# A change to a kernel

A Trainium2 kernel in Tile. Each change is traced through the code before it is run; then its result is given, and at the end why.

## The inputs

From the reference program:

~~~python
kernel_name = 'mk_decoder_preln_d1_seqx_r4_0c82c5'
~~~

The reference program's inputs, by name, type and shape:

~~~text
x: float32 [16, 128, 256]
ctx_1024: float32 [16, 128, 256]
mask_1x1xSxS2_bk0: bool [1, 1, 128, 128]
L0_attn_W_Q: float32 [16, 64, 256]
L0_attn_b_Q: float32 [16, 64]
L0_attn_W_K: float32 [16, 64, 256]
L0_attn_b_K: float32 [16, 64]
L0_attn_W_V: float32 [16, 64, 256]
L0_attn_b_V: float32 [16, 64]
L0_attn_W_O: float32 [16, 256, 64]
L0_attn_b_O: float32 [256]
L0_xattn_Wq: float32 [256, 256]
L0_xattn_bq: float32 [256]
L0_xattn_Wk: float32 [256, 256]
L0_xattn_bk: float32 [256]
L0_xattn_Wv: float32 [256, 256]
L0_xattn_bv: float32 [256]
L0_xattn_Wo: float32 [256, 256]
L0_xattn_bo: float32 [256]
L0_ffn_gate_w: float32 [8, 256]
L0_ffn_gate_b: float32 [8]
L0_ffn_rms_w: float32 [8]
L0_ffn_w1: float32 [8, 256, 512]
L0_ffn_b1: float32 [8, 512]
L0_ffn_w2: float32 [8, 512, 256]
L0_ffn_b2: float32 [8, 256]
~~~

## The kernel

This version passes the check below. Parts that the changes do not touch are left out, as marked.

~~~python
import heapq
import itertools
import math
from contextlib import ExitStack
import concourse.bass as bass
import concourse.tile as tile
from concourse import mybir
from concourse.masks import make_identity
from concourse._compat import with_exitstack
F32 = mybir.dt.float32
U8 = mybir.dt.uint8
I32 = mybir.dt.int32
AF = mybir.ActivationFunctionType
ALU = mybir.AluOpType
AX = mybir.AxisListType
P = 128
B, T, D = 16, 128, 256
NT = B * T
KD = D // P
H1, DH1 = 16, 64
HD1 = H1 * DH1
C1 = HD1 // P
H2, DH2 = 16, 16
C2 = 2
VW = 272
E, F = 8, 512
NF = E * F // P
GB = 2
NG = B // GB
GT = GB * T
NP = NF // 2
MT = 512
HT = MT // 2
LN_EPS = 1e-5
RMS_EPS = 2.0 ** -23
GATE_EPS = 1e-6
MASKED = -1e9
BQ1, BK1, BV1 = 0, 8, 16
BQ2, BK2, BV2 = 24, 28, 32
B1, B2 = 34, 66
NCOL = 82
BO1, BO2, GTB, RMS = 0, 256, 512, 520
NROW = 528
SLOT = 28.2
DUE = dict(
    S0=0.0, S1=1.0, max0=1.2, LNx=2.0, cvr=2.22, max1=2.34, LNxc=2.42, ex0a=2.72, T2b1=3.09,
    T2b2=3.53, T2b1e=3.72, q0=3.96, cvre=4.09, T2b2e=4.32, ex0b=4.44, r0a=4.92, mul0a=5.2,
    T2a1=5.7, ex1a=5.81, q0e=5.9, T2a2=6.14, r0b=6.5, k0=6.57, T2a1e=6.63, mul0b=6.78, ex1b=7.19,
    T2a2e=7.23, r1a=7.83, mul1a=8.11, CQ=8.31, ke0=8.56, r1b=8.76, mul1b=9.13, v0=9.18, q2T=9.38,
    xn1=10.44, T1a1=10.9, ab1=11.04, ve0=11.1, T1a2=11.34, T1a1e=11.54, T1b1=11.77, T1a2e=12.14,
    T1b2=12.21, LN1=12.64, T1b1e=12.74, LN1c=13.06, CS=13.08, T1b2e=13.34, msk0=14.23, SVa=14.25,
    SVb=15.15, atT0=15.42, msk1=16.02, CV=16.15, q1=17.2, atT1=17.21, at2T=17.81, cmax0=18.15,
    LN3=18.94, SO=19.16, q1e=19.29, LN3c=19.36, cex0a=19.66, cmax1=19.89, cex0b=21.03,
    cr0a=21.36, cmul0a=22.23, cex1a=22.4, cr0b=22.6, CO=22.61, xsSO=22.81, bn=23.22,
    cmul0b=23.25, v1=23.47, xsCO=23.72, cex1b=23.78, cr1a=24.06, bn3=24.19, cmul1a=24.34,
    root=24.79, k1=25.19, ve1=25.39, ke1=27.13, cr1b=27.14, ck=27.19, xn=27.27,
    cmul1b=27.42, xn3=27.77, cke=28.26, ab2=28.44, early0=6.65, early1=6.7, early=7.9,
    cross=13.9, st0=14.3, st1=14.8, st2=15.6, st3=16.2, st4=17.4, st5=17.9, st6=18.4, st7=18.9,
    st8=20.0, st9=20.5, st10=21.0, st11=21.5, late=31.7,
)
FIRST_DUE = dict(
    fk0=-11.4, fq0=-9.5, fk0e=-9.4, fq0e=-7.7, fk1=-7.2, norm1=-7.0, S0=-5.4, fk1e=-5.3, fq1=-4.4,
    max0=-4.0, ex0a=-2.7, fLN=-2.65, fq1e=-2.6, fv0=-2.3, fLNc=-1.4, r0a=-1.32, ex0b=-1.3,
    mul0a=-1.2, S1=-0.6, fv0e=0.1, r0b=0.15, mul0b=0.2, max1=0.4, fv1=0.41, ex1a=1.65, fv1e=3.0,
    r1a=3.1, mul1a=3.2, ex1b=3.6, cvre=5.0, r1b=5.1, mul1b=5.2, fab0=5.5, fab1=6.5,
)
PRE_STEPS = ("q0", "k0", "v0", "q1", "v1", "k1")
LATE_STATS = tuple(f"st{n}" for n in range(B - 4))
# ... lines 69 to 89 left out
):
# ... lines 91 to 102 left out
    const = ctx.enter_context(tc.tile_pool(name="const", bufs=1))
    small = ctx.enter_context(tc.tile_pool(name="small", bufs=6))
# ... lines 105 to 107 left out
    wx_p = both.enter_context(tc.tile_pool(name="w_cross", bufs=1))
    work = both.enter_context(tc.tile_pool(name="work", bufs=2))
    ps_mm = both.enter_context(
        tc.tile_pool(name="ps_mm", bufs=4, space=bass.MemoryType.PSUM, side="right")
    )
    ps_sc = scores.enter_context(tc.tile_pool(name="ps_sc", bufs=2, space=bass.MemoryType.PSUM))
    keep = ctx.enter_context(tc.tile_pool(name="keep", bufs=1, side="right"))
    we1 = ctx.enter_context(tc.tile_pool(name="w_experts1", bufs=1, side="right"))
    wp = alone.enter_context(tc.tile_pool(name="w_self", bufs=1, side="right"))
    ap = alone.enter_context(tc.tile_pool(name="a_self", bufs=2, side="right"))
    def psum_sc(name):
        return ps_sc.tile([P, 2, 512], F32, tag="sc", name=name)
    def psum_mm(name):
        return ps_mm.tile([P, 512], F32, tag="mm", name=name)
    ident = const.tile([P, P], F32, tag="ident", name="ident")
    make_identity(nc, ident)
    zeros = work.tile([P, T], F32, tag="xnT2", name="zeros")
    nc.vector.memset(zeros, 0.0)
    mm = psum_mm("mm_0")
    for n in range(11):
        nc.tensor.matmul(mm[:, :T], zeros, zeros, start=True, stop=True)
    xs = const.tile([P, B, D], F32, tag="xs", name="xs")
    wq = keep.tile([P, KD, HD1], F32, tag="k0", name="wq")
    wk = keep.tile([P, KD, HD1], F32, tag="k1", name="wk")
    wv = keep.tile([P, KD, HD1], F32, tag="k2", name="wv")
    wo = wp.tile([P, C1, D], F32, tag="wo", name="wo")
    colv = const.tile([P, NCOL], F32, tag="colv", name="colv")
    rowv = const.tile([P, NROW], F32, tag="rowv", name="rowv")
    msk = const.tile([P, T], U8, tag="msk", name="msk")
    def load_tokens(b0, n=2):
        nc.sync.dma_start(
            out=xs[:, b0 : b0 + n, :], in_=x[b0 : b0 + n].rearrange("b t d -> t b d")
        )
# ... lines 141 to 152 left out
    bqk2 = const.tile([P, 2, C2], F32, tag="bqk2", name="bqk2")
    for n, c0 in enumerate((BQ2, BK2)):
# ... lines 155 to 163 left out
    def context(g):
        c = work.tile([P, KD, GT], F32, tag="ctx", name=f"ctx{g}")
        nc.sync.dma_start(out=c, in_=ctxT[g])
        return c
    contexts = {0: context(0)}
    wx = wx_p.tile([P, 2, KD, D], F32, tag="wx", name="wx")
    wx_vo = wx_p.tile([P, 2, KD, D], F32, tag="wx_vo", name="wx_vo")
# ... lines 171 to 179 left out
    wgt = const.tile([P, KD, 32], F32, tag="wgt", name="wgt")
    nc.gpsimd.memset(wgt, 0.0)
    nc.sync.dma_start(out=wgt[:, :, :E], in_=wg)
    for b0 in range(4, B, 4):
# ... lines 184 to 186 left out
    QN = 4
    w1q, w2q = [None] * QN, [None] * QN
    def load_w1(i, pool):
        w = pool.tile([P, KD, E * F // QN], F32, tag=f"w1_{i}", name=f"w1_{i}")
        nc.sync.dma_start(out=w, in_=w1[:, :, i * E * F // QN : (i + 1) * E * F // QN])
        w1q[i] = w.rearrange("p k (q i c) -> p i k q c", i=2, c=P)
    def load_w2(i, pool):
        w = pool.tile([P, NF // QN, D], F32, tag=f"w2_{i}", name=f"w2_{i}")
        nc.sync.dma_start(out=w, in_=w2[:, NF // QN * i : NF // QN * (i + 1), :])
        w2q[i] = w.rearrange("p (q j) (i c) -> p i j q c", j=2, c=P)
    for i in range(2):
        load_w1(i, we1)
    bk1 = const.tile([P, C1], F32, tag="bk1", name="bk1")
    xnT = const.tile([P, KD, NT], F32, tag="xnT", name="xnT")
    lg = const.tile([P, B, E], F32, tag="lg", name="lg")
    gn = const.tile([P, B], F32, tag="gn", name="gn")
    b2 = const.tile([P, KD], F32, tag="b2", name="b2")
    def col(c, n=1):
        return colv[:, c : c + n]
    def urgent():
        return tc.high_priority()
    events = []
    now = [None]
    def at(name, f, *a):
        if now[0] is None:
            f(*a)
        else:
            heapq.heappush(events, (when(name), next(count), now[0], f, a))
    def due(name, f, *a):
        if now[0] is None:
            with urgent():
                f(*a)
        else:
            at(name, f, *a)
    def when(name):
        s = now[0]
        return s * SLOT + (FIRST_DUE[name] if s == 0 and name in FIRST_DUE else DUE[name])
    count = itertools.count()
    def run_slots(n):
        for s in range(n):
            now[0] = s
            slot(s)
        while events:
            _, _, now[0], f, a = heapq.heappop(events)
            f(*a)
        now[0] = None
    def inverse_root(v, n):
        y = small.tile([P, n], F32, tag=f"root{n}", name="root", bufs=6)
        t = small.tile([P, n], F32, tag=f"root_t{n}", name="root_t", bufs=2)
# ... lines 236 to 250 left out
    def variances(n):
        return small.tile([P, n, 2], F32, tag=f"mv{n}", name="mv")
    def statistics(mv, b):
        st = small.tile([P, 6], F32, tag="st", name="st")
        nc.vector.bn_stats(st, xs[:, b, :])
        nc.vector.bn_aggr(mv, st)
    def inverse_deviations(mv, bs):
        n = len(bs)
        v = small.tile([P, n], F32, tag=f"var{n}", name="var")
        nc.vector.tensor_scalar_add(v, mv[:, :, 1], LN_EPS)
        r = inverse_root(v, n)
        return {b: (mv[:, i, 0:1], r[:, i : i + 1]) for i, b in enumerate(bs)}
    def deviations(bs):
        mv = variances(len(bs))
        for i, b in enumerate(bs):
            statistics(mv[:, i, :], b)
        return inverse_deviations(mv, bs)
    def normalize(b, mean, r):
        xn = work.tile([P, D], F32, tag="xn", name="xn", bufs=6)
        nc.vector.tensor_scalar(xn, xs[:, b, :], mean, r, ALU.subtract, ALU.mult)
        return xn
    def transpose_tokens(xns, dst, name, copy=nc.scalar.copy):
        n = len(xns)
        tr = psum_mm("tr_x")[:, : KD * n * T].rearrange("p (k i t) -> p k i t", k=KD, i=n)
        for i, xn in enumerate(xns):
            for k in range(KD):
                nc.tensor.transpose(tr[:, k, i, :], xn[:, k * P : (k + 1) * P], ident)
        due(name, copy, dst, tr)
    def add_bias(b, r0):
        nc.gpsimd.tensor_add(xs[:, b, :], xs[:, b, :], rowv[:, r0 : r0 + D])
    def softmax(sc, x, h):
        w = {}
        def largest():
            w["pr"] = work.tile([P, 8, T], F32, tag=f"{x}pr", name=f"{x}pr")
            w["nmax"] = small.tile([P, 8], F32, tag="nmax", name="nmax")
            nc.vector.tensor_reduce(w["nmax"], sc, AX.X, ALU.max, negate=True)
        def exponentials(n):
            sums = w["sums", n] = small.tile([P, 4], F32, tag="sums", name="sums", bufs=8)
            for j in range(4):
                i = 4 * n + j
                nc.scalar.activation(
                    w["pr"][:, i, :],
                    sc[:, i, :],
                    AF.Exp,
                    bias=w["nmax"][:, i : i + 1],
                    scale=1.0,
                    accum_out=sums[:, j : j + 1],
                )
        def inverted(n):
            w["rinv", n] = small.tile([P, 4], F32, tag="rinv", name="rinv", bufs=8)
            nc.vector.reciprocal(w["rinv", n], w["sums", n])
        def normalized(n):
            four = w["pr"][:, 4 * n : 4 * n + 4]
            nc.gpsimd.tensor_tensor(
                four, four, w["rinv", n].unsqueeze(2).broadcast_to([P, 4, T]), ALU.mult
            )
# ... lines 307 to 312 left out
    def transposed(w, prT, n, name):
        tr = psum_mm("tr_p").rearrange("p (j t) -> p j t", j=4)
        for j in range(4):
            nc.tensor.transpose(tr[:, j, :], w["pr"][:, 4 * n + j, :], ident)
        due(name, nc.vector.tensor_copy, prT[:, 4 * n : 4 * n + 4, :], tr)
    entry = {}
    def self_norm(b):
        entry["xn1", b] = normalize(b, *first[b])
    def self_norm_transposed(b, name="LN1c"):
        xnT1 = ap.tile([P, KD, 1, T], F32, tag="xnT1", name="xnT1")
        transpose_tokens([entry.pop(("xn1", b))], xnT1, name)
        entry["xnT1", b] = xnT1
    def project(b, w, n, tag):
        mm = psum_mm("mm_qk").rearrange("p (c t) -> p c t", c=4)
        if n == 0:
            entry[tag, b] = ap.tile([P, C1, T], F32, tag=tag, name=tag)
        xnT1 = entry["xnT1", b]
        for i in range(4):
            c = 4 * n + i
            for k in range(KD):
                nc.tensor.matmul(
                    mm[:, i, :],
                    w[:, k, c * P : (c + 1) * P],
                    xnT1[:, k, 0, :],
                    start=(k == 0),
                    stop=(k == KD - 1),
                )
        return entry[tag, b], mm
    def queries(b, n, name="q{}e"):
        qT, mm = project(b, wq, n, "qT")
        due(
            name.format(n),
            nc.vector.tensor_tensor,
            qT[:, 4 * n : 4 * n + 4, :],
            mm,
            col(BQ1 + 4 * n, 4).unsqueeze(2).broadcast_to([P, 4, T]),
            ALU.add,
        )
    def keys(b, n, name="ke{}"):
        kT, mm = project(b, wk, n, "kT")
        def out():
            for i in range(4):
                c = 4 * n + i
                nc.scalar.activation(
                    kT[:, c, :], mm[:, i, :], AF.Identity,
                    bias=bk1[:, c : c + 1], scale=DH1 ** -0.5,
                )
        due(name.format(n), out)
    def values(b, n, name="ve{}"):
        mm = psum_mm("mm_v")
        if n == 0:
            entry["v", b] = ap.tile([P, HD1], F32, tag="v", name="v")
        f = slice(n * 512, (n + 1) * 512)
        for k in range(KD):
            nc.tensor.matmul(
                mm,
                entry["xnT1", b][:, k, 0, :],
                wv[:, k, f],
                start=(k == 0),
                stop=(k == KD - 1),
            )
        due(name.format(n), nc.scalar.copy, entry["v", b][:, f], mm)
    def self_scores(b, half):
        qT, kT = entry["qT", b], entry["kT", b]
        sc = psum_sc("sc1")
        for c in range(4):
            for j in range(2):
                r = slice(j * DH1, (j + 1) * DH1)
                nc.tensor.matmul(
                    sc[:, j, c * T : (c + 1) * T],
                    qT[r, 4 * half + c, :],
                    kT[r, 4 * half + c, :],
                    start=True,
                    stop=True,
                )
        entry["pr", b, half] = softmax(sc.rearrange("p j (c t) -> p (j c) t", c=4), "", half)
    def self_transposed(b, half, n):
        if n == 0:
            entry["prT", b, half] = work.tile([P, 8, T], F32, tag="prT", name="prT")
        transposed(entry["pr", b, half], entry["prT", b, half], n, f"T1{'ab'[half]}{n + 1}e")
    def self_values(b, half):
        if half == 0:
            entry["atT", b] = work.tile([P, C1, T], F32, tag="atT", name="atT")
        v, atT, prT = entry["v", b], entry["atT", b], entry["prT", b, half]
# ... lines 397 to 415 left out
    def self_output(b):
        atT = entry.pop(("atT", b))
        mm = psum_mm("mm_o")
        for c in range(C1):
            nc.tensor.matmul(
                mm[:, :D], atT[:, c, :], wo[:, c, :], start=(c == 0), stop=(c == C1 - 1)
            )
        due("xsSO", nc.vector.tensor_tensor, xs[:, b, :], mm[:, :D], xs[:, b, :], ALU.add)
    def cross_norm(b):
        xnT2 = work.tile([P, KD, 1, T], F32, tag="xnT2", name="xnT2")
        transpose_tokens([entry.pop(("xn", b))], xnT2, "LNxc")
        entry["xnT2", b] = xnT2
    def cross_keys(b):
        kT = work.tile([P, C2, 2, T], F32, tag="k2T", name="k2T")
        g, i = b // GB, b % GB
        mm = psum_mm("mm_k2")[:, : C2 * T].rearrange("p (m t) -> p m t", m=C2)
# ... lines 432 to 440 left out
        def out():
            for m in range(C2):
                for e in range(2):
                    nc.scalar.activation(
                        kT[:, m, e, :],
                        mm[:, m, :],
                        AF.Identity,
                        bias=bkp[:, e, m : m + 1],
                        scale=par[:, e : e + 1],
                    )
# ... lines 451 to 456 left out
        mm = psum_mm("mm_v2")
# ... lines 458 to 473 left out
    def cross_queries(b):
        xnT2 = entry.pop(("xnT2", b))
        qT = work.tile([P, C2, T], F32, tag="q2T", name="q2T")
        mm = psum_mm("mm_q2")[:, : C2 * T].rearrange("p (m t) -> p m t", m=C2)
# ... lines 478 to 493 left out
        qT, kT = entry.pop(("q2T", b)), entry.pop(("k2T", b))
# ... lines 495 to 509 left out
    def cross_softmax(b):
        for h, sc in enumerate(entry.pop(("sc2", b))):
            sc = sc.rearrange("p r (c t) -> p (r c) t", c=4)
            at(
                f"msk{h}",
                nc.vector.copy_predicated,
                sc,
                hidden_keys.unsqueeze(1).broadcast_to([P, 8, T]),
                masked.unsqueeze(2).broadcast_to([P, 8, T]),
            )
            entry["cpr", b, h] = softmax(sc, "c", h)
    def cross_transposed(b, half, n):
        if n == 0:
            entry["cprT", b, half] = work.tile([P, 8, T], F32, tag="cprT", name="cprT")
        transposed(entry["cpr", b, half], entry["cprT", b, half], n, f"T2{'ab'[half]}{n + 1}e")
    def cross_values(b):
        v = v2s[b // GB % 2]
        prT = [entry.pop(("cprT", b, n)) for n in range(2)]
# ... lines 528 to 540 left out
        atT = work.tile([P, C2, T], F32, tag="at2T", name="at2T")
# ... lines 542 to 547 left out
    def cross_output(b):
        atT = entry.pop(("at2T", b))
        mm = psum_mm("mm_o2")
        for k in range(KD):
            nc.tensor.matmul(
                mm[:, :D], atT[:, k, :], wx_vo[:, 1, k, :], start=(k == 0), stop=(k == KD - 1)
            )
        due("xsCO", nc.vector.tensor_tensor, xs[:, b, :], mm[:, :D], xs[:, b, :], ALU.add)
    def normalize_outputs(b1, b2):
        bs = [b for b in (b1, b2) if b is not None]
        w = {}
        def stats(i):
            if not w:
                w["mv"] = variances(len(bs))
            statistics(w["mv"][:, i, :], bs[i])
        def roots():
            w["found"] = inverse_deviations(w["mv"], bs)
        def normal(key, b):
            entry[key, b] = normalize(b, *w["found"][b])
# ... lines 567 to 574 left out
        if b2 is not None:
            at("xn3", normal, "xn3", b2)
    def expert_norm(b, copy=nc.scalar.copy):
        transpose_tokens(
            [entry.pop(("xn3", b))],
            xnT[:, :, b * T : (b + 1) * T].rearrange("p k (i t) -> p k i t", i=1),
            "LN3c",
            copy,
        )
    def gate_logits():
        mm = ps_h.tile([P, MT], F32, tag="hb", name="mm_g")
# ... lines 586 to 595 left out
        lgT = yp.tile([P, MT], F32, tag="yT", name="lgT")
        nc.scalar.copy(lgT, mm)
        return lgT
    def gate_transposed(lgT):
        tr = ps_h.tile([P, 4, P], F32, tag="hb", name="tr_g")
        for i in range(4):
            nc.tensor.transpose(tr[:, i, :], lgT[:, i * T : (i + 1) * T], ident)
        nc.vector.tensor_tensor(
            lg.rearrange("p (r i) e -> p i r e", i=4),
            tr.rearrange("p i (r w) -> p i r w", w=32)[:, :, :, :E],
            rowv[:, GTB : GTB + E].unsqueeze(1).unsqueeze(1).broadcast_to([P, 4, 4, E]),
            ALU.add,
        )
    def gates():
        def each(t):
            return t.unsqueeze(2).broadcast_to([P, B, E])
        sq = small.tile([P, B, E], F32, tag="sq", name="sq", bufs=1)
        nc.vector.tensor_mul(sq, lg, lg)
        ms = small.tile([P, B], F32, tag="ms", name="ms", bufs=1)
# ... lines 615 to 621 left out
        gmax = small.tile([P, B], F32, tag="gmax", name="gmax", bufs=1)
# ... lines 623 to 629 left out
        gsum = small.tile([P, B], F32, tag="gsum", name="gsum", bufs=1)
        nc.vector.tensor_reduce(gsum, lg, AX.X, ALU.add)
        nc.vector.reciprocal(gn, gsum)
        ge = small.tile([P, B], F32, tag="ge", name="ge", bufs=1)
# ... lines 634 to 636 left out
    PRE = 8
    pre = {}
    def pre_hidden(n, copy, name=None):
        p, i = n // 2, n % 2
        if n % 4 == 0:
            two = keep.tile([P, 2, 2, MT], F32, tag=f"k{(n // 4 + 3) % 4}", name="pre")
            pre[p], pre[p + 1] = two[:, 0], two[:, 1]
        mm = psum_mm("mm_h")
# ... lines 645 to 653 left out
    def slot(s):
        for half in range(2):
# ... lines 656 to 670 left out
        if s >= 2:
            at("CV", cross_values, s - 2)
            at("CO", cross_output, s - 2)
        if s >= 3:
            at("LN3", expert_norm, s - 3)
        if s + 2 < B:
            at("xn1", self_norm, s + 2)
            at("ab1", add_bias, s + 2, BO1)
            at("LN1", self_norm_transposed, s + 2)
        if s + 1 < B:
            for n in range(2):
                at(f"q{n}", queries, s + 1, n)
                at(f"k{n}", keys, s + 1, n)
                at(f"v{n}", values, s + 1, n)
        else:
            for n, name in enumerate(PRE_STEPS):
                copy = nc.vector.tensor_copy if name[0] == "q" else nc.scalar.copy
                out = f"q{name[1]}e" if name[0] == "q" else f"{name[0]}e{name[1]}"
                at(name, pre_hidden, n, copy, out)
        if s == 0:
            for n in range(2):
                at(f"fk{n}", keys, 0, n, "fk{}e")
                at(f"fq{n}", queries, 0, n, "fq{}e")
                at(f"fv{n}", values, 0, n, "fv{}e")
                at(f"fab{n}", add_bias, n, BO1)
            def second():
                first.update(deviations([1]))
                self_norm(1)
            at("norm1", second)
            at("fLN", self_norm_transposed, 1, "fLNc")
            mv2 = variances(2)
            for i in range(2):
                at(f"early{i}", statistics, mv2[:, i, :], 2 + i)
            at("early", lambda: first.update(inverse_deviations(mv2, [2, 3])))
            at("cross", for_cross)
            mv = variances(B - 4)
            for i, name in enumerate(LATE_STATS):
                at(name, statistics, mv[:, i, :], 4 + i)
            def rest():
                first.update(inverse_deviations(mv, list(range(4, B))))
            at("late", rest)
    v2s = []
    for i in range(2):
        v2 = wx_p.tile([P, GB, 2 * VW], F32, tag=f"v2_{i}", name=f"v2_{i}")
        nc.gpsimd.memset(v2, 0.0)
        v2s.append(v2)
    first = deviations([0])
    self_norm(0)
    self_norm_transposed(0)
    nc.vector.tensor_scalar_mul(bk1, colv[:, BK1 : BK1 + C1], DH1 ** -0.5)
    hidden_keys = const.tile([P, T], U8, tag="hidden_keys", name="hidden_keys")
    masked = const.tile([P, 1], F32, tag="masked", name="masked")
    par = const.tile([P, 2], F32, tag="par", name="par")
    bkp = const.tile([P, 2, C2], F32, tag="bkp", name="bkp")
# ... lines 725 to 740 left out
    we = ctx.enter_context(
        tc.tile_pool(name="w_experts", bufs=1, side="right", reuse_waits="tile")
# ... lines 743 to 747 left out
    ORDER = (2, 3, 4, 8, 1, 7, 5, 6)
    def sums():
        return [ps_y.tile([P, 2, HT], F32, tag=f"y{n}", name=f"y{n}") for n in range(4)], set()
    def cleared(bank, begun):
        new = bank not in begun
        begun.add(bank)
        return new
    def hidden_late(p):
        for i in range(2):
            h = pre[p][:, i]
            nc.scalar.activation(h, h, AF.Gelu, bias=col(B1 + 2 * p + i))
    def summed_plain(k, p, sums):
        ys, begun = sums
        for j in range(2):
            nc.tensor.matmul(
                ys[k].rearrange("p n t -> p (n t)"),
                w2q[p // (NP // QN)][:, k, j, p % (NP // QN)],
                pre[p][:, j],
                start=cleared(k, begun),
                stop=False,
                skip_group_check=True,
            )
    with tc.manual_schedule(
        engines={mybir.EngineType.PE, mybir.EngineType.Activation}
    ):
# ... lines 773 to 801 left out
        ps_y = ctx.enter_context(
            tc.tile_pool(name="ps_y", bufs=1, space=bass.MemoryType.PSUM, reuse_waits="tile")
        )
        ys = sums()
        def late(p):
            hidden_late(p)
            for k in range(KD):
                summed_plain(k, p, ys)
# ... lines 810 to 824 left out
    we2 = ctx.enter_context(
        tc.tile_pool(name="w_experts2", bufs=1, side="right", reuse_waits="tile")
    )
    load_w2(QN - 1, we2)
    cp = ctx.enter_context(tc.tile_pool(name="w_sums", bufs=1, reuse_waits="tile"))
    hp = ctx.enter_context(tc.tile_pool(name="hidden", bufs=2, reuse_waits="tile"))
    rp = ctx.enter_context(tc.tile_pool(name="right", bufs=2, reuse_waits="tile"))
    yp = ctx.enter_context(tc.tile_pool(name="y", bufs=1, reuse_waits="tile"))
    ps_h = ctx.enter_context(
        tc.tile_pool(name="ps_h", bufs=1, space=bass.MemoryType.PSUM, reuse_waits="tile")
    )
    def combined(w, pool, name):
        a = [[w[:, i, j] for j in range(2)] for i in range(2)]
        more = pool.tile([P, 3, NP // QN, P], F32, tag=name, name=name)
        s1, s2, s4 = (more[:, n] for n in range(3))
        nc.vector.tensor_add(s1, a[1][0], a[1][1])
        nc.vector.tensor_sub(s2, s1, a[0][0])
        nc.vector.tensor_sub(s4, a[0][1], s2)
        nc.vector.tensor_sub(a[1][0], a[0][0], a[1][0])
        return [a[0][0], a[0][1], s4, a[1][1], s1, s2, a[1][0]]
    def right(t, b11, b12, b21, b22):
        t1, t2, t3, t4 = (t[:, n] for n in range(4))
        nc.vector.tensor_sub(t1, b12, b11)
        nc.vector.tensor_sub(t3, b22, b12)
        nc.vector.tensor_sub(t2, b22, t1)
        nc.vector.tensor_sub(t4, b21, t2)
        return [b11, b21, b22, t4, t1, t2, t3]
    def token_factors(m):
        t = rp.tile([P, 4, HT], F32, tag="xt", name="xt")
        x4 = [[xnT[:, k, m * MT + n * HT : m * MT + (n + 1) * HT] for n in range(2)] for k in range(2)]
        return right(t, x4[0][0], x4[0][1], x4[1][0], x4[1][1])
    def product(out, left, rights, n, p, **flags):
        q = NP // QN
        nc.tensor.matmul(out, left[p // q][n - 1][:, p % q], rights[n - 1], **flags)
    def hidden_first(p, xr):
        a, b, e, f = (
            ps_h.tile([P, MT], F32, tag=f"h{n}", name=f"h{n}")[:, :HT] for n in "abef"
# ... lines 862 to 867 left out
        u = hp.tile([P, 4, HT], F32, tag="u", name="u")
# ... lines 869 to 873 left out
    def hidden_last(p, xr, first):
        a, e, f, u = first
        add = dict(start=False, stop=True, skip_group_check=True)
# ... lines 877 to 879 left out
        h = hp.tile([P, 2, 2, HT], F32, tag="h", name="h")
        c = hp.tile([P, 2, HT], F32, tag="c", name="c")
# ... lines 882 to 887 left out
        t = hp.tile([P, 4, HT], F32, tag="t", name="t")
        return right(t, h[:, 0, 0], h[:, 0, 1], h[:, 1, 0], h[:, 1, 1])
    def summed(ns, p, hr, sums):
        ys, begun = sums
        for n in ns:
            i = ORDER.index(n)
            product(
                ys[i // 2][:, i % 2], left2, hr, n, p,
                start=cleared(i // 2, begun), stop=(p == NP - 1), skip_group_check=True,
            )
    def emptied(sums, plain):
        y0, y1, y2, y3 = sums[0]
        yT = yp.tile([P, KD, MT], F32, tag="yT", name="yT")
        u = rp.tile([P, 4, HT], F32, tag="xt", name="yu")
# ... lines 902 to 913 left out
        def plus(y, other):
            nc.vector.tensor_add(y, y, other)
# ... lines 916 to 929 left out
    def summed_last(p, hr, sums):
        ys = {n: sums[0][i // 2][:, i % 2] for i, n in enumerate(ORDER)}
        yT = yp.tile([P, KD, MT], F32, tag="yT", name="yT")
        u = hp.tile([P, 4, HT], F32, tag="u", name="yu")
        def plus(out, k, y, other):
            nc.vector.scalar_tensor_tensor(out, y, b2[:, k : k + 1], other, ALU.add, ALU.add)
        def completed(*ns):
            summed(ns, p, hr, sums)
# ... lines 938 to 952 left out
    def finished(m, yT):
        def rest(i, bank):
            tr = ps_h.tile([P, 4, P], F32, tag=bank, name="tr_y")
            for j in range(2):
                for k in range(KD):
                    t0 = (2 * i + j) * P
                    nc.tensor.transpose(tr[:, 2 * j + k, :], yT[:, k, t0 : t0 + P], ident)
            ot = rp.tile([P, 2, D], F32, tag="ot", name="ot")
            b0 = m * (MT // P) + 2 * i
            for j in range(2):
                nc.vector.scalar_tensor_tensor(
                    ot[:, j, :],
                    tr[:, 2 * j : 2 * j + 2, :].rearrange("p k t -> p (k t)"),
                    gn[:, b0 + j : b0 + j + 1],
                    xs[:, b0 + j, :],
                    ALU.mult,
                    ALU.add,
                )
            nc.sync.dma_start(out=out[b0 : b0 + 2].rearrange("b t d -> t b d"), in_=ot)
        return rest
    left1, left2 = [None] * QN, [None] * QN
    def combine(i):
        pools = ((keep, f"k{2 * i}"), (keep, f"k{2 * i + 1}")) if i < 2 else (
            (cp, f"w1c_{i}"), (cp, f"w2c_{i}")
        )
        left1[i] = combined(w1q[i], *pools[0])
        left2[i] = combined(w2q[i], *pools[1])
    def experts():
        nonlocal ys
        rest = out = None
        xr = token_factors(0)
        combine(2)
        combine(3)
        for p in range(5, PRE - 1):
            for k in range(KD):
                summed_plain(k, p, ys)
        before = None
        for m in range(NT // MT):
            for p in range(0 if m else PRE, NP):
                if m and p == 0:
                    xr = token_factors(m)
                first = hidden_first(p, xr)
                if before is None:
                    summed_plain(0, PRE - 1, ys)
                else:
                    if before[0] == 0:
                        ys = sums()
                    summed((1, 2, 3), *before, ys)
                now = p, hidden_last(p, xr, first)
                if m == 0 and p == PRE + 2:
                    lgT = gate_logits()
                if m == 0 and p == PRE + 3:
                    gate_transposed(lgT)
                if p == 1 and out is not None:
                    rest = finished(m - 1, summed_up_later(*out))
                if p in (2, 3) and rest is not None:
                    rest(p - 2, "hb")
                if before is None:
                    summed_plain(1, PRE - 1, ys)
                else:
                    summed((7, 5, 6, 4), *before, ys)
                    if before[0] == NP - 1:
                        out = emptied(ys, m == 1)
                if m == 0 and p in (PRE, PRE + 1):
                    combine(p - PRE)
                if m == 0 and p == PRE + 3:
                    gates()
                before = now
        rest = finished(m, summed_last(*before, ys))
        for i, bank in enumerate(("hb", "hf")):
            rest(i, bank)
# ... lines 1024 to 1027 left out
    def by_rows(w):
        return w.reshape(-1, P, w.shape[1]).transpose(1, 0, 2)
    def padded_heads(w):
        w = w.reshape(H2, DH2, *w.shape[1:])
        wide = np.zeros((H2, 32, *w.shape[2:]), w.dtype)
        wide[:, :DH2] = w
        return wide.reshape(H2 * 32, *w.shape[2:])
    def columns(v):
        return v.reshape(-1, P).T
# ... lines 1037 to 1061 left out
def kernel(**inputs):
# ... lines 1063 to 1066 left out
    for name, a in _laid_out(inputs).items():
        arrays[f"in_{name}"] = a
        args.append(
            nc.dram_tensor(f"in_{name}", a.shape, mybir.dt.from_np(a.dtype), kind="ExternalInput").ap()
        )
    args.append(nc.dram_tensor("out_x", (B, T, D), F32, kind="ExternalOutput").ap())
# ... lines 1073 to 1077 left out
~~~

## The check

Each version is built for the chip and then run in the instruction-level simulator with its race detector on. The run must end, and the outputs must be finite and agree with the reference within bounds. A version can fail by a data race, a semaphore race, a deadlock, NaN or inf, wrong values, a read of memory that it has not written, or a refusal by the build. The simulator fills memory that was never written with NaN and refuses most reads of bytes that still belong to an earlier tile. Tile gives a tile its slot at its first write; tiles of one tag take their slots in the order in which the code first writes them, while other ready work may be reordered; a deadlock over slots is found when the kernel is built.

## Change 1, to the kernel above

~~~diff
--- before.py
+++ after.py
@@ -41,30 +41,45 @@
 NCOL = 82
 BO1, BO2, GTB, RMS = 0, 256, 512, 520
 NROW = 528
-SLOT = 28.2
+SLOT = 27.34
+EXTRA = 7.5
 DUE = dict(
-    S0=0.0, S1=1.0, max0=1.2, LNx=2.0, cvr=2.22, max1=2.34, LNxc=2.42, ex0a=2.72, T2b1=3.09,
-    T2b2=3.53, T2b1e=3.72, q0=3.96, cvre=4.09, T2b2e=4.32, ex0b=4.44, r0a=4.92, mul0a=5.2,
-    T2a1=5.7, ex1a=5.81, q0e=5.9, T2a2=6.14, r0b=6.5, k0=6.57, T2a1e=6.63, mul0b=6.78, ex1b=7.19,
-    T2a2e=7.23, r1a=7.83, mul1a=8.11, CQ=8.31, ke0=8.56, r1b=8.76, mul1b=9.13, v0=9.18, q2T=9.38,
-    xn1=10.44, T1a1=10.9, ab1=11.04, ve0=11.1, T1a2=11.34, T1a1e=11.54, T1b1=11.77, T1a2e=12.14,
-    T1b2=12.21, LN1=12.64, T1b1e=12.74, LN1c=13.06, CS=13.08, T1b2e=13.34, msk0=14.23, SVa=14.25,
-    SVb=15.15, atT0=15.42, msk1=16.02, CV=16.15, q1=17.2, atT1=17.21, at2T=17.81, cmax0=18.15,
-    LN3=18.94, SO=19.16, q1e=19.29, LN3c=19.36, cex0a=19.66, cmax1=19.89, cex0b=21.03,
-    cr0a=21.36, cmul0a=22.23, cex1a=22.4, cr0b=22.6, CO=22.61, xsSO=22.81, bn=23.22,
-    cmul0b=23.25, v1=23.47, xsCO=23.72, cex1b=23.78, cr1a=24.06, bn3=24.19, cmul1a=24.34,
-    root=24.79, k1=25.19, ve1=25.39, ke1=27.13, cr1b=27.14, ck=27.19, xn=27.27,
-    cmul1b=27.42, xn3=27.77, cke=28.26, ab2=28.44, early0=6.65, early1=6.7, early=7.9,
-    cross=13.9, st0=14.3, st1=14.8, st2=15.6, st3=16.2, st4=17.4, st5=17.9, st6=18.4, st7=18.9,
-    st8=20.0, st9=20.5, st10=21.0, st11=21.5, late=31.7,
+    S0=0.0, S1=1.0, max0=1.2, LNx=2.0, LN3=2.22, max1=2.34, LNxc=2.42, cvr=2.44, LN3c=2.72,
+    ex0a=3.02, T2b1=3.31, T2b2=3.75, T2b1e=3.94, CQ=4.18, cvre=4.39, T2b2e=4.54, ex0b=4.74,
+    T2a1=5.05, r0a=5.14, q2T=5.27, mul0a=5.42, T2a2=5.49, T2a1e=5.69, q1x=5.92, ex1a=6.11,
+    T2a2e=6.28, xn1=6.5, q1y=6.82, r0b=6.88, mul0b=7.16, qu0=7.49, r1a=7.69, v1=7.72, ex1b=7.99,
+    mul1a=8.19, qu1=8.21, qu2=8.64, qu3=9.07, LN1=9.44, r1b=9.56, ve1=9.64, q2x=9.66,
+    mul1b=9.84, LN1c=10.1, q2y=10.11, qc00=10.4, tf=10.62, ab1=11.0, qc1=11.21, CS=11.23,
+    qc0=11.56, msk0=12.38, T1a1=12.4, T1a2=12.84, T1a1e=13.03, T1b1=13.27, T1a2e=13.53,
+    msk1=13.57, T1b2=13.71, T1b1e=14.03, CV=14.24, T1b2e=14.53, cmax0=14.76, SVa=15.29,
+    at2T=15.9, cex0a=16.08, SVb=16.19, cmax1=16.24, CO=17.19, atT0=17.38, cex0b=17.45,
+    atT1=17.98, k1x=18.05, cr0a=18.58, xsCO=18.71, cex1a=18.82, cmul0a=18.86, k1y=18.95,
+    cr0b=19.05, bn3=19.18, SO=19.85, cmul0b=19.88, ku0=20.2, cr1a=20.4, cex1b=20.7, cmul1a=20.9,
+    ku1=20.92, ku2=21.35, ku3=22.03, cr1b=22.38, cmul1b=22.9, k2x=23.3, xsSO=23.5, k2y=23.75,
+    bn=23.91, kc00=23.95, root=24.51, ck=24.65, v0=25.52, cke=25.72, kc1=26.86, kc0=27.21,
+    ve0=27.44, xn=27.65, xn3=27.98, ab2=28.15, st0=14.3, st1=14.8, st2=15.6, st3=16.2, st4=17.4,
+    st5=17.9, st6=18.4, st7=18.9, st8=20.0, st9=20.5, st10=21.0, st11=21.5, late=3.3,
 )
 FIRST_DUE = dict(
-    fk0=-11.4, fq0=-9.5, fk0e=-9.4, fq0e=-7.7, fk1=-7.2, norm1=-7.0, S0=-5.4, fk1e=-5.3, fq1=-4.4,
-    max0=-4.0, ex0a=-2.7, fLN=-2.65, fq1e=-2.6, fv0=-2.3, fLNc=-1.4, r0a=-1.32, ex0b=-1.3,
-    mul0a=-1.2, S1=-0.6, fv0e=0.1, r0b=0.15, mul0b=0.2, max1=0.4, fv1=0.41, ex1a=1.65, fv1e=3.0,
-    r1a=3.1, mul1a=3.2, ex1b=3.6, cvre=5.0, r1b=5.1, mul1b=5.2, fab0=5.5, fab1=6.5,
+    fk0=-11.4, fq0=-9.5, fk0e=-9.4, fq0e=-7.7, fk1=-7.2, norm1=-7.0, S0=-5.4, fk1e=-5.3,
+    fq1=-4.4, max0=-4.0, ex0a=-2.7, fLN=-2.65, fq1e=-2.6, fv0=-2.3, fLNc=-1.4, r0a=-1.32,
+    ex0b=-1.3, mul0a=-1.2, S1=-0.6, fv0e=0.1, r0b=0.15, mul0b=0.2, max1=0.4, fv1=0.41,
+    ex1a=1.65, cvr=2.22, fv1e=3.0, r1a=3.1, mul1a=3.2, ex1b=3.6, q0=3.96, cvre=5.0, r1b=5.1,
+    mul1b=5.2, fab0=5.5, fab1=6.5, k0=6.57, early0=6.65, early1=6.7, q0e=7.0, early=7.9,
+    ke0=8.56, v0=9.18, xn1=10.44, T1a1=10.9, ab1=11.04, ve0=11.1, T1a2=11.34, T1a1e=11.54,
+    T1b1=11.77, T1a2e=12.14, T1b2=12.21, LN1=12.64, T1b1e=12.74, LN1c=13.06, T1b2e=13.34,
+    w0=13.6, cross=13.7, tf=13.9, SVa=14.25, SVb=15.15, atT0=15.42, q1=17.2, atT1=17.21,
+    SO=19.16, q1e=19.29, xsSO=22.81, bn=23.22, v1=23.47, k1=24.0, root=24.79, ck=25.2,
+    ve1=25.39, ke1=25.6, q1x=26.9, cke=27.0, xn=27.27, w1=27.3, qu0=27.4, q1y=27.8, qu1=28.2,
+    ab2=28.44, k1x=28.7, qu2=28.8, qu3=29.2, ku0=29.3, ku1=29.85, q2x=30.5, q2y=30.95,
+    qc00=31.0, k1y=31.85, qc1=32.0, qc0=32.4, k2x=32.8, ku2=32.9, ku3=33.3, kc00=33.3, k2y=33.4,
+    kc1=34.5, kc0=34.9,
 )
-PRE_STEPS = ("q0", "k0", "v0", "q1", "v1", "k1")
+PRE_STEPS = (
+    (14, "q1x", "qu1"), (14, "k1x", "kc00"),
+    (15, "q1x", "qu1"), (15, "v1", "ve1"), (15, "k1x", "kc00"), (15, "v0", "ve0"),
+)
+ON_ACT = ('T1a', 'T1b')
 LATE_STATS = tuple(f"st{n}" for n in range(B - 4))
 @with_exitstack
 def decoder_layer(
@@ -194,9 +209,13 @@
         w = pool.tile([P, NF // QN, D], F32, tag=f"w2_{i}", name=f"w2_{i}")
         nc.sync.dma_start(out=w, in_=w2[:, NF // QN * i : NF // QN * (i + 1), :])
         w2q[i] = w.rearrange("p (q j) (i c) -> p i j q c", j=2, c=P)
-    for i in range(2):
-        load_w1(i, we1)
+    load_w1(0, we1)
+    places = (
+        keep.tile([P, 4 * 512], F32, tag="k3", name="sums_q"),
+        we1.tile([P, 4 * 512], F32, tag="w1_1", name="sums_k"),
+    )
     bk1 = const.tile([P, C1], F32, tag="bk1", name="bk1")
+    bqk01 = const.tile([P, 2, C1 // 2], F32, tag="bqk01", name="bqk01")
     xnT = const.tile([P, KD, NT], F32, tag="xnT", name="xnT")
     lg = const.tile([P, B, E], F32, tag="lg", name="lg")
     gn = const.tile([P, B], F32, tag="gn", name="gn")
@@ -220,7 +239,9 @@
             at(name, f, *a)
     def when(name):
         s = now[0]
-        return s * SLOT + (FIRST_DUE[name] if s == 0 and name in FIRST_DUE else DUE[name])
+        if s == 0:
+            return FIRST_DUE[name] if name in FIRST_DUE else DUE[name]
+        return EXTRA + s * SLOT + DUE[name]
     count = itertools.count()
     def run_slots(n):
         for s in range(n):
@@ -266,7 +287,7 @@
             statistics(mv[:, i, :], b)
         return inverse_deviations(mv, bs)
     def normalize(b, mean, r):
-        xn = work.tile([P, D], F32, tag="xn", name="xn", bufs=6)
+        xn = work.tile([P, D], F32, tag="xn", name="xn", bufs=4)
         nc.vector.tensor_scalar(xn, xs[:, b, :], mean, r, ALU.subtract, ALU.mult)
         return xn
     def transpose_tokens(xns, dst, name, copy=nc.scalar.copy):
@@ -314,36 +335,60 @@
         tr = psum_mm("tr_p").rearrange("p (j t) -> p j t", j=4)
         for j in range(4):
             nc.tensor.transpose(tr[:, j, :], w["pr"][:, 4 * n + j, :], ident)
-        due(name, nc.vector.tensor_copy, prT[:, 4 * n : 4 * n + 4, :], tr)
+        copy = nc.scalar.copy if name[:3] in ON_ACT else nc.vector.tensor_copy
+        due(name, copy, prT[:, 4 * n : 4 * n + 4, :], tr)
+    def combined(a, more):
+        a = [[a[:, i, j] for j in range(2)] for i in range(2)]
+        s1, s2, s4 = (more[:, n] for n in range(3))
+        nc.vector.tensor_add(s1, a[1][0], a[1][1])
+        nc.vector.tensor_sub(s2, s1, a[0][0])
+        nc.vector.tensor_sub(s4, a[0][1], s2)
+        nc.vector.tensor_sub(a[1][0], a[0][0], a[1][0])
+        return [a[0][0], a[0][1], s4, a[1][1], s1, s2, a[1][0]]
+    def right(t, b11, b12, b21, b22):
+        t1, t2, t3, t4 = (t[:, n] for n in range(4))
+        nc.vector.tensor_sub(t1, b12, b11)
+        nc.vector.tensor_sub(t3, b22, b12)
+        nc.vector.tensor_sub(t2, b22, t1)
+        nc.vector.tensor_sub(t4, b21, t2)
+        return [b11, b21, b22, t4, t1, t2, t3]
     entry = {}
     def self_norm(b):
         entry["xn1", b] = normalize(b, *first[b])
-    def self_norm_transposed(b, name="LN1c"):
-        xnT1 = ap.tile([P, KD, 1, T], F32, tag="xnT1", name="xnT1")
-        transpose_tokens([entry.pop(("xn1", b))], xnT1, name)
-        entry["xnT1", b] = xnT1
+    def self_norm_transposed(bs, name="LN1c"):
+        g = bs[0] // 2
+        if bs[0] % 2 == 0:
+            entry["xnT1", g] = ap.tile([P, KD, 2, T], F32, tag="xnT1", name="xnT1")
+        i = bs[0] % 2
+        transpose_tokens(
+            [entry.pop(("xn1", b)) for b in bs], entry["xnT1", g][:, :, i : i + len(bs), :], name
+        )
+    def tokens(b, k):
+        return entry["xnT1", b // 2][:, k, b % 2, :]
+    def half_tile(b, tag, n):
+        entry[tag, b, n] = ap.tile(
+            [P, 4, T], F32, tag=f"{tag}{n}", name=f"{tag}{n}", bufs=3 - n
+        )
+        return entry[tag, b, n]
     def project(b, w, n, tag):
         mm = psum_mm("mm_qk").rearrange("p (c t) -> p c t", c=4)
-        if n == 0:
-            entry[tag, b] = ap.tile([P, C1, T], F32, tag=tag, name=tag)
-        xnT1 = entry["xnT1", b]
         for i in range(4):
             c = 4 * n + i
             for k in range(KD):
                 nc.tensor.matmul(
                     mm[:, i, :],
                     w[:, k, c * P : (c + 1) * P],
-                    xnT1[:, k, 0, :],
+                    tokens(b, k),
                     start=(k == 0),
                     stop=(k == KD - 1),
                 )
-        return entry[tag, b], mm
+        return half_tile(b, tag, n), mm
     def queries(b, n, name="q{}e"):
         qT, mm = project(b, wq, n, "qT")
         due(
             name.format(n),
             nc.vector.tensor_tensor,
-            qT[:, 4 * n : 4 * n + 4, :],
+            qT,
             mm,
             col(BQ1 + 4 * n, 4).unsqueeze(2).broadcast_to([P, 4, T]),
             ALU.add,
@@ -354,34 +399,99 @@
             for i in range(4):
                 c = 4 * n + i
                 nc.scalar.activation(
-                    kT[:, c, :], mm[:, i, :], AF.Identity,
+                    kT[:, i, :], mm[:, i, :], AF.Identity,
                     bias=bk1[:, c : c + 1], scale=DH1 ** -0.5,
                 )
         due(name.format(n), out)
+    paired = {}
+    def weight_sums(n):
+        f = slice(n * 512, (n + 1) * 512)
+        nc.vector.tensor_scalar_mul(wk[:, :, f], wk[:, :, f], DH1 ** -0.5)
+        for x, w in (("q", wq), ("k", wk)):
+            a = w[:, :, f].rearrange("p k (q i c) -> p i k q c", i=2, c=P)
+            more = places["qk".index(x)][:, n * 768 : (n + 1) * 768]
+            paired[x, n] = combined(a, more.rearrange("p (n q c) -> p n q c", n=3, c=P))
+    def pair_factors(b0):
+        t = places[b0 // 2 % 2][:, 1536:].rearrange("p (n t) -> p n t", n=4)
+        x4 = [[tokens(b0 + i, k) for i in range(2)] for k in range(2)]
+        paired[b0] = right(t, x4[0][0], x4[0][1], x4[1][0], x4[1][1])
+    def paired_steps(x, b0, n):
+        v = {}
+        bias = col(BQ1, C1) if x == "q" else bk1
+        bias = [bias[:, 4 * n + i : 4 * n + 4 : 2] for i in range(2)]
+        b01 = bqk01[:, "qk".index(x), 2 * n : 2 * n + 2]
+        def product(m, out, **flags):
+            for q in range(2):
+                nc.tensor.matmul(
+                    out[:, q, :], paired[x, n][m - 1][:, q], paired[b0][m - 1],
+                    skip_group_check=True, **flags,
+                )
+        def bank():
+            t = psum_mm("mm_qk").rearrange("p (o q t) -> p o q t", o=2, t=T)
+            return t[:, 0], t[:, 1]
+        def with_bias(out, y, i):
+            for q in range(2):
+                nc.scalar.activation(
+                    out[:, q], y[:, q], AF.Identity, bias=bias[i][:, q : q + 1], scale=1.0
+                )
+        def first():
+            v["a"], v["b"] = bank()
+            product(1, v["a"], start=True, stop=True)
+            product(6, v["b"], start=True, stop=True)
+            u = v["u"] = ap.tile([P, 2, 2, T], F32, tag="su", name="su")
+            due(f"{x}u0", with_bias, u[:, 0], v["a"], 1)
+            due(f"{x}u1", nc.vector.tensor_tensor, u[:, 0], u[:, 0], v["b"], ALU.add)
+        def second():
+            v["f"], v["e"] = bank()
+            product(7, v["f"], start=True, stop=True)
+            product(5, v["e"], start=True, stop=True)
+            v["out"] = [
+                half_tile(b0 + i, f"{x}T", n).rearrange("p (q i) t -> p i q t", i=2)
+                for i in range(2)
+            ]
+            u, out = v["u"], v["out"]
+            due(f"{x}u2", nc.vector.tensor_tensor, u[:, 1], u[:, 0], v["f"], ALU.add)
+            due(f"{x}u3", nc.vector.tensor_tensor, out[1][:, 1], u[:, 1], v["e"], ALU.add)
+        def third():
+            product(2, v["a"], start=False, stop=True)
+            due(f"{x}c00", with_bias, v["out"][0][:, 0], v["a"], 0)
+        def fourth():
+            product(4, v["f"], start=False, stop=True)
+            product(3, v["e"], start=False, stop=True)
+            u, out = v["u"], v["out"]
+            due(f"{x}c1", nc.vector.tensor_tensor, out[0][:, 1], u[:, 0], v["f"], ALU.add)
+            def rest():
+                for q in range(2):
+                    nc.vector.scalar_tensor_tensor(
+                        out[1][:, 0, q], v["e"][:, q], b01[:, q : q + 1], u[:, 0, q],
+                        ALU.add, ALU.add,
+                    )
+            due(f"{x}c0", rest)
+        return {f"{x}1x": first, f"{x}1y": second, f"{x}2x": third, f"{x}2y": fourth}
     def values(b, n, name="ve{}"):
         mm = psum_mm("mm_v")
-        if n == 0:
+        if ("v", b) not in entry:
             entry["v", b] = ap.tile([P, HD1], F32, tag="v", name="v")
         f = slice(n * 512, (n + 1) * 512)
         for k in range(KD):
             nc.tensor.matmul(
                 mm,
-                entry["xnT1", b][:, k, 0, :],
+                tokens(b, k),
                 wv[:, k, f],
                 start=(k == 0),
                 stop=(k == KD - 1),
             )
         due(name.format(n), nc.scalar.copy, entry["v", b][:, f], mm)
     def self_scores(b, half):
-        qT, kT = entry["qT", b], entry["kT", b]
+        qT, kT = entry["qT", b, half], entry["kT", b, half]
         sc = psum_sc("sc1")
         for c in range(4):
             for j in range(2):
                 r = slice(j * DH1, (j + 1) * DH1)
                 nc.tensor.matmul(
                     sc[:, j, c * T : (c + 1) * T],
-                    qT[r, 4 * half + c, :],
-                    kT[r, 4 * half + c, :],
+                    qT[r, c, :],
+                    kT[r, c, :],
                     start=True,
                     stop=True,
                 )
@@ -673,19 +783,26 @@
             at("CO", cross_output, s - 2)
         if s >= 3:
             at("LN3", expert_norm, s - 3)
-        if s + 2 < B:
-            at("xn1", self_norm, s + 2)
-            at("ab1", add_bias, s + 2, BO1)
-            at("LN1", self_norm_transposed, s + 2)
+        bs = [2, 3] if s == 0 else [s + 3, s + 4] if s % 2 and s + 4 < B else []
+        for b in bs:
+            at("xn1", self_norm, b)
+            at("ab1", add_bias, b, BO1)
+        if bs:
+            at("LN1", self_norm_transposed, bs)
+            at("tf", pair_factors, bs[0])
+        b0 = s + 2 - s % 2
+        if b0 < B:
+            for x in "qk":
+                for name, f in paired_steps(x, b0, s % 2).items():
+                    at(name, f)
         if s + 1 < B:
             for n in range(2):
-                at(f"q{n}", queries, s + 1, n)
-                at(f"k{n}", keys, s + 1, n)
                 at(f"v{n}", values, s + 1, n)
-        else:
-            for n, name in enumerate(PRE_STEPS):
-                copy = nc.vector.tensor_copy if name[0] == "q" else nc.scalar.copy
-                out = f"q{name[1]}e" if name[0] == "q" else f"{name[0]}e{name[1]}"
+        if s == B - 2:
+            at("S0", load_w1, 1, we1)
+        for n, (s1, name, out) in enumerate(PRE_STEPS):
+            if s1 == s:
+                copy = nc.vector.tensor_copy if out == "qu1" else nc.scalar.copy
                 at(name, pre_hidden, n, copy, out)
         if s == 0:
             for n in range(2):
@@ -693,11 +810,14 @@
                 at(f"fq{n}", queries, 0, n, "fq{}e")
                 at(f"fv{n}", values, 0, n, "fv{}e")
                 at(f"fab{n}", add_bias, n, BO1)
+                at(f"q{n}", queries, 1, n)
+                at(f"k{n}", keys, 1, n)
+                at(f"w{n}", weight_sums, n)
             def second():
                 first.update(deviations([1]))
                 self_norm(1)
             at("norm1", second)
-            at("fLN", self_norm_transposed, 1, "fLNc")
+            at("fLN", self_norm_transposed, [1], "fLNc")
             mv2 = variances(2)
             for i in range(2):
                 at(f"early{i}", statistics, mv2[:, i, :], 2 + i)
@@ -716,8 +836,10 @@
         v2s.append(v2)
     first = deviations([0])
     self_norm(0)
-    self_norm_transposed(0)
+    self_norm_transposed([0])
     nc.vector.tensor_scalar_mul(bk1, colv[:, BK1 : BK1 + C1], DH1 ** -0.5)
+    for n, b in enumerate((col(BQ1, C1), bk1)):
+        nc.vector.tensor_sub(bqk01[:, n, :], b[:, 0::2], b[:, 1::2])
     hidden_keys = const.tile([P, T], U8, tag="hidden_keys", name="hidden_keys")
     masked = const.tile([P, 1], F32, tag="masked", name="masked")
     par = const.tile([P, 2], F32, tag="par", name="par")
@@ -833,22 +955,6 @@
     ps_h = ctx.enter_context(
         tc.tile_pool(name="ps_h", bufs=1, space=bass.MemoryType.PSUM, reuse_waits="tile")
     )
-    def combined(w, pool, name):
-        a = [[w[:, i, j] for j in range(2)] for i in range(2)]
-        more = pool.tile([P, 3, NP // QN, P], F32, tag=name, name=name)
-        s1, s2, s4 = (more[:, n] for n in range(3))
-        nc.vector.tensor_add(s1, a[1][0], a[1][1])
-        nc.vector.tensor_sub(s2, s1, a[0][0])
-        nc.vector.tensor_sub(s4, a[0][1], s2)
-        nc.vector.tensor_sub(a[1][0], a[0][0], a[1][0])
-        return [a[0][0], a[0][1], s4, a[1][1], s1, s2, a[1][0]]
-    def right(t, b11, b12, b21, b22):
-        t1, t2, t3, t4 = (t[:, n] for n in range(4))
-        nc.vector.tensor_sub(t1, b12, b11)
-        nc.vector.tensor_sub(t3, b22, b12)
-        nc.vector.tensor_sub(t2, b22, t1)
-        nc.vector.tensor_sub(t4, b21, t2)
-        return [b11, b21, b22, t4, t1, t2, t3]
     def token_factors(m):
         t = rp.tile([P, 4, HT], F32, tag="xt", name="xt")
         x4 = [[xnT[:, k, m * MT + n * HT : m * MT + (n + 1) * HT] for n in range(2)] for k in range(2)]
@@ -975,8 +1081,9 @@
         pools = ((keep, f"k{2 * i}"), (keep, f"k{2 * i + 1}")) if i < 2 else (
             (cp, f"w1c_{i}"), (cp, f"w2c_{i}")
         )
-        left1[i] = combined(w1q[i], *pools[0])
-        left2[i] = combined(w2q[i], *pools[1])
+        for left, w, (pool, tag) in ((left1, w1q, pools[0]), (left2, w2q, pools[1])):
+            more = pool.tile([P, 3, NP // QN, P], F32, tag=tag, name=tag)
+            left[i] = combined(w[i], more)
     def experts():
         nonlocal ys
         rest = out = None
~~~

### Trace

1. Hunks in order.
- Timing tables: new `SLOT`, `EXTRA`, `DUE`, `FIRST_DUE`, `PRE_STEPS`, `ON_ACT`.
- `load_w1(1)` deferred; `places` take tags `k3` (keep) and `w1_1` (we1), [P, 2048] each; new `bqk01`.
- `when`: slots s ≥ 1 shift by `EXTRA`.
- `xn` bufs 6 to 4.
- `transposed`: T1 copies go to ScalarE; `combined` and `right` move up; `xnT1` holds two batches; `qT`/`kT` split into halves with bufs 3 and 2.
- New `weight_sums`, `pair_factors`, `paired_steps` (tags `mm`, `su`); `values` allocates on first use; `self_scores` indexes the halves.
- `slot`: paired norms and projections, new pre steps.
- `bqk01` filled; `combine` allocates `more` itself.

2. Algebra. `combined` returns [A11, A12, S4, A22, S1, S2, S3] and `right` returns [B11, B21, B22, T4', T1, T2, T3], with T4' = B21 − T2. C11 = P1+P2; U2 = P1+P6; U3 = U2+P7; C22 = U3+P5; C21 = U2+P7+P4; C12 = U2+P5+P3. The code forms `u[:, 0]` = P1+bias1+P6, `out[1][:, 1]` = u1+P5, `out[0][:, 1]` = u0+f, `out[1][:, 0]` = e+b01+u0 with b01 = bias0 − bias1. These agree provided f holds P7+P4, e holds P5+P3 and a holds P1+P2, which depends on PSUM accumulation.

3. Indices. `"p k (q i c) -> p i k q c"` makes column chunk 2q+i; `half_tile(...).rearrange("p (q i) t -> p i q t", i=2)` uses the same chunk. `bias[:, 4 * n + i : 4 * n + 4 : 2]` gives chunks 4n+i and 4n+i+2, and `b01` columns 2n, 2n+1 are pairs (4n, 4n+1) and (4n+2, 4n+3). The mapping is consistent. `more` covers [0, 1536) and the token factors [1536, 2048), inside 2048 columns.

4. PSUM layout. `bank()` takes one `psum_mm` tile of [P, 512] fp32, one 2 KiB bank, split o=2, q=2, t=128: `a` is columns 0–255, `b` 256–511. Each matmul writes all 128 partitions. The Trainium skill, PSUM — Partial Sum Buffer, states that a first matmul clears the written-bits over the whole bank on the quadrants it writes, that a matmul without that flag overwrites where the bit is clear, and that matmuls land in program order.

5. Bits in `first`. `product` passes `**flags` to both q, so four matmuls carry `start=True`:
- P1 q0: clear bank, set 0–127.
- P1 q1: clear bank, set 128–255.
- P6 q0: clear bank, set 256–383.
- P6 q1: clear bank, set 384–511.

Only 384–511 stay set. The data remain, so `u0` and `u1` read correct P1 and P6.

6. Does `third` accumulate? `product(2, v["a"], start=False, stop=True)` writes 0–127 and 128–255, both clear. The engine reads in between change no bits. P2 overwrites P1, and `with_bias` stores P2+bias0 in `out[0][:, 0]` instead of P1+P2+bias0. The missing term A11·B11 is half of the contraction over D.

7. Second bank. `product(7, v["f"], start=True)` then `product(5, v["e"], start=True)` again leave only 384–511 set, that is e at q=1. In `fourth`, `product(4, v["f"], start=False)` overwrites P7 on both q; `product(3, v["e"], start=False)` overwrites P5 at q=0 and adds at q=1. So C21 lacks P7 and half of C12 lacks P5. The expert code avoids this with `start=cleared(i // 2, begun)`, one start per bank; the new code has no such guard, and `skip_group_check=True` is passed on every product. Queries and keys of batches 2 to 15 are wrong, finite, on every schedule, first at `qc00`=31.0 of slot 0.

8. Is `wk` or `wq` altered before a plain use? `weight_sums(0)` at 13.6 rewrites half 0; plain users are fk0 −11.4, fq0 −9.5, q0 3.96, k0 6.57. `weight_sums(1)` at 27.3 follows q1 17.2 and k1 24.0. All are traced earlier, so Tile orders the rewrite behind them. `paired[x, 0]` is first read at q1x=26.9; `paired[x, 1]` at 7.5+27.34+5.92=40.76.

9. Token factors. `places[b0 // 2 % 2]` alternates. Pair 2 is written at 13.9 (after LN1c 13.06) into place 1 and last read in slot 1 (k2y at 58.59). Pair 4 is written in slot 1 at 45.46 into place 0. Pair 6 rewrites place 1 in slot 3 at 100.14. Pair 14 (index 7, place 1) is written in slot 11 and last read in slot 13, before `load_w1(1, we1)` takes tag `w1_1` at S0 of slot 14. `first` for batches 4 and 5 comes from `late` at 3.3? With s=0, `when("late")` gives 3.3, while `statistics` st0 to st11 are due at 14.3 to 21.5.

10. Following that order. `mv = variances(B - 4)`, `at(name, statistics, mv[:, i, :], 4 + i)` and `at("late", rest)` are all printed inside `if s == 0:`. `late` is absent from `FIRST_DUE`, so `when` returns `DUE["late"]` = 3.3; the old value 31.7 lay after st11. The diff shows no hunk that moves `late` to slot 1, where it would fall at 38.14. The heap therefore pops `rest` at 3.3, and `inverse_deviations` traces `nc.vector.tensor_scalar_add(v, mv[:, :, 1], LN_EPS)` on the `mv12` tile before any `bn_aggr` has written it. Tile tracks dependencies from access history, so the later writes are ordered after this read. The read touches a tile never written. The resulting `r` for batches 4 to 15 goes into `first` and is used by `normalize` from slot 1 (xn1 at 41.34). A tile gets its slot at its first write, so the build may also object; the Trainium skill does not say.

11. Slots. Tag `mm` has 4 buffers and each paired chain now holds two from 1x to c0. In slot 0, q holds banks from 26.9 and 27.8 until 31.0 and 32.4; k takes a third at 28.7 and a fourth at 31.85. Cross steps that also use `mm` are partly left out, so a slot deadlock cannot be settled from the printed lines. `su` has 2 buffers for q and k. `qT0` has 3: batches 2, 3 are written at 29.2 after batch 0 is consumed, with batch 1 live. SBUF totals cannot be formed.

12. Engines. The ScalarE copies read PSUM and write SBUF in fp32; each new VectorE instruction has at most one PSUM input, and all operands start at partition 0. Both are legal.

13. Weighing. Two faults follow on every schedule. The read of unwritten `mv` at 3.3 in slot 0 comes long before the lost accumulations at 31.0, which show only in the final comparison. The unwritten read should be met first, reported as a read of memory never written; NaN in `var12` or a build refusal over the slotless tile are the alternatives, and wrong values stand behind them.

Verdict before the run: it reads memory that it has not written, or goes out of bounds (chance of passing: 3 in 100).

### Result

The version read memory that it had not written, or went out of bounds.

~~~text
RuntimeError: Attempt to read data for sbuf tensor mv_199 (id: 45) accessed memory that's uninitialized
~~~

## Trying a fix

Step 10 names it: `mv_199` fits the statistics tile that `rest` reads at `late=3.3`, before st0=14.3 to st11=21.5. The repair needs a time after 21.5. Steps 5 to 7 find the second fault, also mended: every `start=True` clears the bank, so each needs only one.

~~~diff
--- before.py
+++ after.py
@@ -59,5 +59,5 @@
     bn=23.91, kc00=23.95, root=24.51, ck=24.65, v0=25.52, cke=25.72, kc1=26.86, kc0=27.21,
     ve0=27.44, xn=27.65, xn3=27.98, ab2=28.15, st0=14.3, st1=14.8, st2=15.6, st3=16.2, st4=17.4,
-    st5=17.9, st6=18.4, st7=18.9, st8=20.0, st9=20.5, st10=21.0, st11=21.5, late=3.3,
+    st5=17.9, st6=18.4, st7=18.9, st8=20.0, st9=20.5, st10=21.0, st11=21.5, late=31.7,
 )
 FIRST_DUE = dict(
@@ -421,9 +421,9 @@
         bias = [bias[:, 4 * n + i : 4 * n + 4 : 2] for i in range(2)]
         b01 = bqk01[:, "qk".index(x), 2 * n : 2 * n + 2]
-        def product(m, out, **flags):
+        def product(m, out, start, stop):
             for q in range(2):
                 nc.tensor.matmul(
                     out[:, q, :], paired[x, n][m - 1][:, q], paired[b0][m - 1],
-                    skip_group_check=True, **flags,
+                    start=start and q == 0, stop=stop, skip_group_check=True,
                 )
         def bank():
@@ -438,5 +438,5 @@
             v["a"], v["b"] = bank()
             product(1, v["a"], start=True, stop=True)
-            product(6, v["b"], start=True, stop=True)
+            product(6, v["b"], start=False, stop=True)
             u = v["u"] = ap.tile([P, 2, 2, T], F32, tag="su", name="su")
             due(f"{x}u0", with_bias, u[:, 0], v["a"], 1)
@@ -445,5 +445,5 @@
             v["f"], v["e"] = bank()
             product(7, v["f"], start=True, stop=True)
-            product(5, v["e"], start=True, stop=True)
+            product(5, v["e"], start=False, stop=True)
             v["out"] = [
                 half_tile(b0 + i, f"{x}T", n).rearrange("p (q i) t -> p i q t", i=2)
~~~

At 31.7 all twelve statistics are traced, and `xn1` of slot 1 follows at 41.34. One start per bank leaves the other columns clear, so P1, P6, P7 and P5 overwrite and P2, P4 and P3 add, as `cleared` already relies on in the expert code. No tile or byte is added, and the failing version already built, so space and slots should hold. The risk lies in left-out lines and in faults that the early stop hid. Chance of passing: 85 in 100.

The patched version passed the check.

The run confirms that the patched version passes: the unwritten read is gone and the sums agree with the reference, though it was not run on a chip. The patch cures both faults and keeps the paired projections and the rest of the retiming; it takes back one entry, `late`. The two parts were tried together, so no run proves the change of the start flags alone.

## Why change 1 failed

The deciding rule is in the code: `at("late", rest)` stands under `if s == 0:` and `late` is not in `FIRST_DUE`, so `when` returns its `DUE` entry with no offset. Before the change `late=31.7` protected these lines.

For the second fault the rule is in the Trainium skill, PSUM — Partial Sum Buffer: a first matmul clears the written-bits of its whole bank. A chip would be harmed by the early read: batches 4 to 15 would be scaled by roots of stale SBUF bytes (not run).

The trace in hindsight. Step 10 decided it, by evaluating `when("late")` at s=0. Steps 5 to 7 hold for the second fault, which the first run stopped too early to reach; no run shows its wrong values.

Step 11 is false in "batches 2, 3 are written at 29.2": `qu3` at 29.2 writes `out[1][:, 1]`, batch 3 alone; batch 2 is first written by `qc00` at 31.0. Its "holds two from 1x to c0" is also false: the second bank is taken at 1y and the first is last read at `c00`, so a chain holds two only from 1y to `c00`, as the times in the step's next sentence show.

The first result settles that the build accepted the read of the unwritten tile (step 10) and found no slot deadlock or lack of space (step 11, which left both open). The patched version then ran to the end.

To carry over. When a change retimes a table that sets trace order, evaluate the timing function for the slot in which each event is actually queued, and check that every reader still falls after the writes whose values it needs.
